# A change to a kernel

A Trainium2 kernel in raw Bass. Each change is traced through the code before it is run; then its result is given, and at the end why.

## The inputs

From the reference program:

~~~python
kernel_name = 'mk_seq_preln_d2_jaxref_r8_31c526'
~~~

The reference program's inputs, by name, type and shape:

~~~text
L0_attn_x: float32 [2, 1024, 128]
L0_attn_Wq: float32 [128, 128]
L0_attn_bq: float32 [128]
L0_attn_Wk: float32 [128, 128]
L0_attn_bk: float32 [128]
L0_attn_Wv: float32 [128, 128]
L0_attn_bv: float32 [128]
L0_attn_Wo: float32 [128, 128]
L0_attn_bo: float32 [128]
L0_ffn_w_gate: float32 [352, 128]
L0_ffn_w_up: float32 [352, 128]
L0_ffn_w_down: float32 [128, 352]
L1_attn_log_A: float32 [128, 32]
L1_attn_B_w: float32 [32, 128]
L1_attn_B_b: float32 [32]
L1_attn_C_w: float32 [32, 128]
L1_attn_C_b: float32 [32]
L1_attn_D_skip: float32 [128]
L1_attn_dt_w: float32 [128, 128]
L1_attn_dt_b: float32 [128]
L1_ffn_gate_w: float32 [128, 8]
L1_ffn_w1: float32 [8, 128, 512]
L1_ffn_b1: float32 [8, 512]
L1_ffn_w2: float32 [8, 512, 128]
L1_ffn_b2: float32 [8, 128]
~~~

## The kernel

This version passes the check below. Parts that the changes do not touch are left out, as marked.

~~~python
from contextlib import ExitStack
import numpy as np
import concourse.bass as bass
from concourse import mybir
F32 = mybir.dt.float32
BF16 = mybir.dt.bfloat16
F32R = mybir.dt.float32r
I32 = mybir.dt.int32
ALU = mybir.AluOpType
ACT = mybir.ActivationFunctionType
AX = mybir.AxisListType
P = 128
BATCH = 2
SEQ = 1024
TOKENS = BATCH * SEQ
D = 128
TILES = TOKENS // P
BANK = 512
CHUNKS = TOKENS // BANK
EPS = 1e-5
HEADS = 16
HD = D // HEADS
QUAD = 4
PASSES = BATCH * HEADS // QUAD
QC = QUAD * HD
KT = SEQ // P
PARTS = 3
PAIRED = ((0, 2), (0, 0), (0, 1), (1, 0), (1, 1), (2, 0))
COPIES = tuple(tuple(slice(r[0], r[-1] + 1, r[1] - r[0] if len(r) > 1 else 1) for r in
                     ([n for n, pair in enumerate(PAIRED) if pair[kind] == part] for part in range(PARTS))) for kind in range(2))
# ... lines 31 to 35 left out
STEPS = 2 * KT
MAX_TILES = 2
PASS_TILES = QUAD * KT
# ... lines 39 to 52 left out
EXPERTS = 8
HIDDEN = 512
HT = HIDDEN // P
UNITS = EXPERTS * CHUNKS
# ... lines 57 to 61 left out
def build_kernel(nc, i, out):
    ctx = ExitStack()
    def sb(name, shape, dt=F32):
        return ctx.enter_context(nc.sbuf_tensor(name, shape, dt))
    def sem(name):
        return ctx.enter_context(nc.semaphore(name))
    with ctx:
        ps = ctx.enter_context(nc.psum_tensor("ps", [P, 8, BANK], F32))
# ... lines 70 to 76 left out
        none_b = sb("none_b", [P, 2], BF16)
# ... lines 78 to 93 left out
        ssm_t = sb("ssm_t", [P, 3, D])
        b1t = sb("b1t", [P, EXPERTS * (HT + 1)])
        first = sb("first", [P, EXPERTS])
        phase = ExitStack()
        def sb(name, shape, dt=F32):
            return phase.enter_context(nc.sbuf_tensor(name, shape, dt))
        w4 = sb("w4", [P, 4, D])
# ... lines 101 to 107 stand in the diff
        qs, ks = ([pair[n] for pair in stacks] for n in range(2))
        qm, km = ([sb(f"{w}{n}", [P, 2, BANK], BF16) for n in range(SETS)] for w in ("qm", "km"))
        prob = sb("prob", [P, 8, BANK])
# ... lines 111 to 119 stand in the diff
        nmax_k = sb("nmax_k", [P, 2, 2, QUAD, 4])
        nmax_p = sb("nmax_p", [P, 32], BF16)
        nmax_t = sb("nmax_t", [P, 2, 32], BF16)
        o_sb = sb("o_sb", [P, 2, BANK])
        late = v[:].rearrange("p a k c -> p (a k c)")
        den = sb("den", [P, BATCH, HEADS * SEQ // P])
        rden = sq[:].rearrange("p (b t) c -> p b (t c)", b=BATCH)
# ... lines 127 to 148 left out
        dtb = sb("dtb", [P, 2, KT, D])
        dtxt = sb("dtxt", [P, BATCH, KT, D])
        bt = sb("bt", [P, BATCH, KT, NSTATE])
# ... lines 152 to 158 left out
        term = sb("term", [P, CHUNKS, BANK])
# ... lines 160 to 168 left out
        over("over_bt", BATCH * KT * NSTATE)
# ... lines 170 to 176 left out
        q_dram = nc.dram_tensor("q_dram", (PASSES, 2, len(PAIRED), QC, BANK), BF16, kind="Internal").ap()
        k_dram = nc.dram_tensor("k_dram", (PASSES, 2, len(PAIRED), QC, BANK), BF16, kind="Internal").ap()
        o_dram = nc.dram_tensor("o_dram", (PASSES, P, SEQ), F32, kind="Internal").ap()
        c_dram = nc.dram_tensor("c_dram", (EXPERTS, TOKENS), F32, kind="Internal").ap()
        s_dram = nc.dram_tensor("s_dram", (BATCH, NSTATE, SEQ), F32, kind="Internal").ap()
        r_dram = nc.dram_tensor("r_dram", (BATCH, HEADS, SEQ), F32, kind="Internal").ap()
        s_x = [sem(f"s_x{n}") for n in range(2)]
        s_w = sem("s_w")
        s_const = sem("s_const")
        s_centred = sem("s_centred")
        s_squared = sem("s_squared")
        s_var = sem("s_var")
        s_rstd = sem("s_rstd")
        s_normed = sem("s_normed")
        s_turned = sem("s_turned")
        s_xt = sem("s_xt")
        s_v1 = sem("s_v1")
        s_p1 = sem("s_p1")
# ... lines 195 to 201 stand in the diff
        s_part2 = sem("s_part2")
        s_part3 = sem("s_part3")
# ... lines 204 to 209 stand in the diff
        s_qk = [sem(f"s_qk{n}") for n in range(SETS)]
        s_qm = [sem(f"s_qm{n}") for n in range(SETS)]
        s_score = sem("s_score")
        s_max = sem("s_max")
        s_nmax = sem("s_nmax")
        s_nrow = [sem(f"s_nrow{n}") for n in range(2)]
        s_prow = [sem(f"s_prow{n}") for n in range(2)]
# ... lines 217 to 298 left out
        count = {"dve": 0, "pool": 0}
        def dve_step(ins):
            count["dve"] += 1
            ins.then_inc(s_v1, 1)
            nc.vector.wait_ge(s_v1, count["dve"])
        def pool_step(ins):
            count["pool"] += 1
            ins.then_inc(s_p1, 1)
            nc.gpsimd.wait_ge(s_p1, count["pool"])
        def bc(ap2, n):
            return ap2.unsqueeze(2).to_broadcast([ap2.shape[0], ap2.shape[1], n])
        PIECES = ((0, 0), (0, 1), (1, 1), (1, 0), (2, 0), (2, 1), (3, 0), (3, 1))
        def part(u, n):
            return parts[:, u, n] if u < 6 else num_b[:, (PARTS * (u - 6) + n) * BANK:(PARTS * (u - 6) + n + 1) * BANK]
# ... lines 313 to 316 left out
        def copies_of(u, part, group):
            c, kind = PIECES[u]
            dst = (q_dram, k_dram)[kind][4 * (c // 2) + group, c % 2, COPIES[kind][part]]
            src = part_rows(u, slice(QC * group, QC * (group + 1)))[:, part].unsqueeze(1)
            return dst.rearrange("n c t -> c n t"), src.to_broadcast([QC, dst.shape[0], BANK])
        def copy_to(u, copy, groups):
            c, kind = PIECES[u]
            dst = (q_dram, k_dram)[kind][4 * (c // 2) + groups.start:4 * (c // 2) + groups.stop, c % 2, copy]
            return dst, part_rows(u, slice(QC * groups.start, QC * groups.stop))[:, PAIRED[copy][kind]]
# ... lines 326 to 335 left out
        def unit_of(m):
            return FIRST_UNITS[m] if m < len(FIRST_UNITS) else divmod(m, CHUNKS)
# ... lines 338 to 348 left out
        def norm_dve_a(k, h, between=None):
            a, b = h * TILES // 2, (h + 1) * TILES // 2
            dve_step(nc.vector.tensor_reduce(stat[:, 0, a:b], x[:, a:b, :], AX.X, ALU.add))
# ... lines 352 to 355 left out
            nc.vector.scalar_tensor_tensor(xc[:, a:b, :], bc(stat[:, 0, a:b], D), -1.0 / D, x[:, a:b, :],
                                           ALU.mult, ALU.add).then_inc(s_centred, 1)
        def norm_dve_var(k, h):
            a, b = h * TILES // 2, (h + 1) * TILES // 2
            nc.vector.wait_ge(s_squared, 2 * k + h + 1 - 2 * (k >= 2))
            nc.vector.tensor_reduce(stat[:, 2, a:b], sq[:, a:b, :], AX.X, ALU.add).then_inc(s_var, 1)
        def norm_dve_scale(k, h):
# ... lines 363 to 366 left out
            nc.vector.tensor_tensor(xc[:, a:b, :], xc[:, a:b, :], bc(stat[:, 3, a:b], D),
                                    ALU.mult).then_inc(s_normed, 1)
        def norm_dve_mean(k, h):
            a, b = h * TILES // 2, (h + 1) * TILES // 2
            dve_step(nc.vector.tensor_reduce(stat[:, 0, a:b], x[:, a:b, :], AX.X, ALU.add))
            nc.vector.tensor_scalar(stat[:, 1, a:b], stat[:, 0, a:b], -1.0 / D, None, ALU.mult).then_inc(s_centred, 1)
# ... lines 373 to 381 left out
        def spread_act(k, h):
# ... lines 383 to 387 left out
            for t in range(a, b):
                ins = nc.scalar.activation(sq[:, t, :], x[:, t, :], ACT.Square, bias=stat[:, 1, t:t + 1],
                                           accum_out=stat[:, 2, t:t + 1])
            ins.then_inc(s_var, 1)
        def scale_act(k, h):
# ... lines 393 to 396 left out
            for t in range(a, b):
                ins = nc.scalar.activation(xc[:, t, :], x[:, t, :], ACT.Identity, scale=stat[:, 3, t:t + 1],
                                           bias=stat[:, 0, t:t + 1])
            ins.then_inc(s_normed, 1)
        def norm_pool(k, h):
# ... lines 402 to 406 left out
            pool_step(nc.gpsimd.tensor_scalar(stat[:, 3, a:b], stat[:, 2, a:b], 1.0 / D, EPS, ALU.mult, ALU.add))
            ins = nc.gpsimd.tensor_tensor(stat[:, 3, a:b], stat[:, 3, a:b], expo[:, a:b], ALU.pow)
            if (k, h) in ((1, 1), (2, 0)):
                pool_step(ins)
                ins = nc.gpsimd.tensor_tensor(stat[:, 0, a:b], stat[:, 1, a:b], stat[:, 3, a:b], ALU.mult)
            ins.then_inc(s_rstd, 1)
        def turn_pe(k, g, bank=None):
            bank = g if bank is None else bank
# ... lines 415 to 417 left out
            for j in range(4):
                mm = nc.tensor.transpose(ps[:, bank, j * P:(j + 1) * P], xc[:, 4 * g + j, :], ident[:])
            mm.then_inc(s_turned, 1)
        def turn_act(k, g, bank=None):
            bank = g if bank is None else bank
# ... lines 423 to 427 left out
            nc.scalar.activation(xt[:, g * BANK:(g + 1) * BANK], ps[:, bank, :], ACT.Copy).then_inc(s_xt, 1)
# ... lines 429 to 434 left out
        def quant(n, src, dst, ready, free=None, scaled=None, rounded=None, before_last=None):
# ... lines 436 to 442 left out
            dve_step(nc.vector.tensor_scalar(blk[:, 1], blk[:, 0], 1.0 / 6.0, 1e-12, ALU.mult, ALU.max))
            dve_step(nc.vector.reciprocal(blk[:, 2], blk[:, 1]))
            dve_step(nc.vector.scalar_tensor_tensor(blocks(q), blocks(src), -BELOW, bc(blk[:, 2], QB), ALU.mult, ALU.mult))
# ... lines 446 to 448 left out
                                             ALU.bitwise_and, ALU.bitwise_or))
            dve_step(nc.vector.scalar_tensor_tensor(q, e, HALF_STEP, q, ALU.add, ALU.add))
            if rounded:
                rounded()
            dve_step(nc.vector.scalar_tensor_tensor(q, e, HALF_STEP, q, ALU.add, ALU.subtract))
            if before_last:
                before_last()
# ... lines 456 to 463 stand in the diff
        HEAD_LOADS = 16 * 2 * 2
        STORES = 16 * PARTS
        @block.sync
        def _(sp):
            xv = i["L0_attn_x"].rearrange("b (t p) c -> p (b t) c", p=P)
            for h in range(2):
                sp.dma_start(x[:, 8 * h:8 * h + 8, :], xv[:, 8 * h:8 * h + 8, :]).then_inc(s_x[h], 16)
            sp.dma_start(ident[:], i["ident"]).then_inc(s_w, 16)
# ... lines 472 to 483 stand in the diff
                    src = i["L0_ffn_w_" + w]
                    sp.dma_start(wf[:, 3 * n * D:(3 * n + 2) * D].rearrange("p (t c) -> p t c", c=D),
                                 src[0:2 * P].rearrange("(t p) c -> p t c", p=P)).then_inc(s_wf, 16)
                    sp.dma_start(wf[0:FFN - 2 * P, (3 * n + 2) * D:(3 * n + 3) * D], src[2 * P:FFN]).then_inc(s_wf, 16)
                sp.dma_start(wf[:, 6 * D:WF], i["L0_ffn_w_down"]).then_inc(s_wf, 16)
            def load_scan_weights():
                col = lambda name: i["L1_attn_" + name].rearrange("(p o) -> p o", o=1)
# ... lines 491 to 493 left out
                for n in range(4):
                    rows = slice(NSTATE * n, NSTATE * (n + 1))
                    for m, w in enumerate("BC"):
# ... lines 497 to 505 left out
                for j in range(QUAD):
                    sp.dma_start(wo_late[32 * j:32 * j + HD], wt[STORED[1].stop + HD * j:STORED[1].stop + HD * (j + 1), 5, :]).then_inc(s_wo, 16)
            def store_part(u, part, group=0):
                sp.wait_ge((s_part1, s_part2, s_part3)[part], u + 1)
                sp.dma_start(*copies_of(u, part, group)).then_inc(s_parts_out[u], 16)
            def store_group(group):
                for u in range(CHUNKS):
                    for part in range(PARTS):
                        store_part(u, part, group)
            def group_stored(group):
                for u in range(CHUNKS):
                    sp.wait_ge(s_parts_out[u], STORES * (group + 1))
# ... lines 518 to 524 left out
            def load(it, p):
                for f in range(2):
                    load_stack(qs[p], q_dram, it, f, s_qk[p])
                    load_stack(ks[p], k_dram, it, f, s_qk[p])
# ... lines 529 to 536 left out
            for u, part in ((0, 0), (1, 0), (0, 1), (2, 0), (0, 2), (1, 1), (1, 2)):
                store_part(u, part)
# ... lines 539 to 543 left out
            load_stack(ks[0], k_dram, 0, 0, s_first)
            store_part(2, 2)
            for part in range(PARTS):
                store_part(3, part)
            sp.wait_ge(s_parts_out[2], STORES)
            load_stack(ks[0], k_dram, 0, 1, s_first)
            sp.wait_ge(s_parts_out[3], STORES)
            load_stack(qs[0], q_dram, 0, 1, s_second_half)
            store_group(1)
            store_maxima(0, 0, 0)
            group_stored(1)
            load_heads(1, 1, 0)
# ... lines 556 to 565 stand in the diff
                        load_heads(it + 2, (p + 2) % SETS, f)
                if more:
                    store_out(it, 0)
                if more:
                    store_maxima(it + 1, (p + 1) % SETS, 0)
                if meanwhile:
# ... lines 572 to 577 stand in the diff
            def load_out(b):
                sp.wait_ge(s_o_out[0], 16 * (4 * b + 4 - b + 1))
                sp.wait_ge(s_o_out[1], 16 * (4 * b + 4 - b + 1))
                rows = o_dram[4 * b:4 * b + 4 - b].rearrange("q (h r) t -> (q h) r t", r=32)
                sp.dma_start(den[STORED[b], b], rows[:, HD]).then_inc(s_od[b], 16)
                sp.dma_start(num[STORED[b], b * SEQ:(b + 1) * SEQ], rows[:, 0:HD]).then_inc(s_num, 16)
            def load_denominators(b):
# ... lines 585 to 587 left out
                sp.wait_ge(s_od[b], 32)
                sp.dma_start(rden[STORED[b], b], r_dram[b, 0:heads].unsqueeze(1).to_broadcast([heads, HD, SEQ])).then_inc(s_num, 16)
                sp.wait_ge(s_num, 32 * (b + 1))
                sp.sem_inc(s_ready, 1)
            def load_stored():
                load_out(1)
                load_denominators(1)
# ... lines 595 to 602 stand in the diff
            for it in range(PASSES):
                one_pass(it, it % SETS, it < PASSES - 1, it + SETS if it + SETS < PASSES else None,
                         {0: second_load, 1: second_batch, 2: load_ffn_weights, 3: load_scan_weights,
                          4: lambda: load_out(0), 5: lambda: load_denominators(0), 7: load_stored}.get(it))
            def load_expert(e, p):
                sp.dma_start(w12[p][:, 0], i["L1_ffn_w1"][bass.ds(e, 1)].rearrange("o c h -> c (o h)")).then_inc(s_w12[p], 16)
                sp.dma_start(w12[p][:, 1].rearrange("p (t c) -> p t c", c=D),
                             i["L1_ffn_w2"][bass.ds(e, 1)].rearrange("o (t p) c -> p (o t) c", p=P)).then_inc(s_w12[p], 16)
            def load_gate(e, p):
                sp.dma_start(gate[:, p], c_dram[bass.ds(e, 1)].to_broadcast([P, TOKENS])).then_inc(s_gate[p], 16)
# ... lines 613 to 618 left out
            def load_c(m):
                if m >= RING:
                    sp.wait_ge(s_hc, m - RING + 1)
                b, n = divmod(m, NSTATE)
                sp.dma_start(cbr[:, m % RING], s_dram[b, n:n + 1].to_broadcast([P, SEQ])).then_inc(s_c[m % RING], 16)
# ... lines 624 to 640 left out
            def load_half_gate(e, b):
                w = slice(b * SEQ, (b + 1) * SEQ)
                sp.dma_start(gate[:, e % 2, w], c_dram[e:e + 1, w].to_broadcast([P, SEQ])).then_inc(s_gate[e % 2], 16)
# ... lines 644 to 664 left out
            for c in range(CHUNKS):
                sp.wait_ge(s_final, c + 1)
                sp.dma_start(ov[:, 4 * c:4 * c + 4], x[:, 4 * c:4 * c + 4]).then_inc(s_out, 16)
            sp.wait_ge(s_out, 16 * CHUNKS)
        @block.gpsimd
        def _(pool):
            nc.gpsimd.memset(zero[:], 0.0)
            nc.gpsimd.memset(none_b[:], 0.0)
            nc.gpsimd.memset(wo_late[:], 0.0)
            nc.gpsimd.memset(ks[0][:], 1.0).then_inc(s_set[0], 1)
# ... lines 675 to 679 left out
            for n in range(SETS):
                ins = nc.gpsimd.memset(vq[n][:], 1.0)
            pool_step(ins)
            def third_part(u):
                b = u % 2
                pool.wait_ge(s_rest, u + 1)
                pool.wait_ge(s_part2, u + 1)
                nc.gpsimd.tensor_tensor(part(u, 2), rest[:, b], part(u, 1), ALU.subtract).then_inc(s_part3, 1)
            for u in range(2 * CHUNKS):
                b = u % 2
# ... lines 690 to 696 stand in the diff
                    third_part(u)
            def values(it, p):
                nc.gpsimd.tensor_copy(vq[p][:, :, :, 0:HD], v[:, bass.ds(it, 1)].rearrange(
                    "p o k (h d) -> p (o k) h d", d=HD)).then_inc(s_vq, 1)
            def store_maxima(it, p, half):
                pool.wait_ge(s_nmax, 2 * it + half + 1)
                for z in range(4):
                    pool.dma_start(maxima_rows(p, half, 1, z), nmax_t[32 * z + 16:32 * z + 32, half, :]).then_inc(s_prow[half], 16)
            def store_piece(u):
                pool.wait_ge(s_part1, u + 1)
# ... lines 707 to 710 left out
            pool.wait_ge(s_v, 4)
            for p in range(SETS):
                values(p, p)
            for n in range(1, SETS):
                nc.gpsimd.memset(ks[n][:], 1.0).then_inc(s_set[n], 1)
            store_maxima(0, 0, 0)
            for it in range(PASSES):
                if it < 2:
                    store_piece(CHUNKS + 2 * it)
                store_maxima(it, it % SETS, 1)
                if it < 2:
                    store_piece(CHUNKS + 2 * it + 1)
                if it + 1 < PASSES:
                    store_maxima(it + 1, (it + 1) % SETS, 0)
                if it + SETS < PASSES:
                    pool.wait_ge(s_pv, STEPS * (it + 1))
                    values(it + SETS, it % SETS)
# ... lines 728 to 731 left out
            def outflow(m):
# ... lines 733 to 736 left out
                nc.gpsimd.tensor_tensor(hc[:, m % RING], hst[:, m % RING], cbr[:, m % RING], ALU.mult).then_inc(s_hc, 1)
            def upper_weights(e):
# ... lines 739 to 742 left out
                nc.gpsimd.tensor_tensor(w12_h[e % 3][:], w12[p], zero[:].unsqueeze(2).to_broadcast([P, 2, HIDDEN]),
                                        ALU.subtract).then_inc(s_w_h, 1)
            def lower_weights(e):
                p = e % 2
                pool.wait_ge(s_w_h, e + 1)
                nc.gpsimd.tensor_tensor(w12_l[e % 3][:], w12[p], w12_h[e % 3][:].bitcast(F32), ALU.subtract).then_inc(s_w_l, 1)
# ... lines 749 to 769 left out
        def _(act):
            for h in range(2):
                norm_act(0, h)
            act.wait_ge(s_wt_ps, 1)
            nc.scalar.activation(wt[:, 0:4, :], ps[:, 4, :], ACT.Copy).then_inc(s_wt, 1)
            nc.scalar.activation(wt[:, 4:6, :], ps[:, 5, 0:2 * D], ACT.Copy).then_inc(s_wt, 1)
            nc.scalar.activation(bperm[:], ps[:, 5, 2 * D:2 * D + 4].rearrange("p (n k) -> p n k", k=2), ACT.Copy).then_inc(s_wt, 1)
# ... lines 777 to 788 stand in the diff
                    turn_act(0, 2)
                    turn_act(0, 3)
                if u % CHUNKS == CHUNKS - 1:
                    second_part(u)
            def one_pass(it, first, earlier, between={}):
                for s in range(STEPS):
                    if s in between:
# ... lines 796 to 805 left out
                    if s == KT:
# ... lines 807 to 809 left out
            def evacuate(it, half):
                act.wait_ge(s_pv, STEPS * it + KT * (half + 1))
                act.wait_ge(s_o_out[half], 16 * (it + 1))
                nc.scalar.activation(o_sb[:, half], ps[:, 7], ACT.Copy).then_inc(s_o, 1)
# ... lines 814 to 819 left out
            def turned_weights():
                act.wait_ge(s_wft_ps, 1)
                nc.scalar.activation(wgu_t[:], ps[:, 1:3, 0:FFN], ACT.Copy).then_inc(s_wft, 1)
                nc.scalar.activation(wd_t[:, 0:2], ps[:, 3, 0:2 * D].rearrange("p (t c) -> p t c", c=D), ACT.Copy).then_inc(s_wft, 1)
                nc.scalar.activation(wd_t[0:FFN - 2 * P, 2], ps[0:FFN - 2 * P, 3, 2 * D:3 * D], ACT.Copy).then_inc(s_wft, 1)
            def turned_x(g, bank):
                act.wait_ge(s_turned, 4 + g + 1)
                act.wait_ge(s_v_ps, 4)
                nc.scalar.activation(xt[:, g * BANK:(g + 1) * BANK], ps[:, bank, :], ACT.Copy).then_inc(s_xt, 1)
# ... lines 829 to 831 left out
            def turned_hidden(g):
                for j in range(3):
# ... lines 834 to 837 left out
                    nc.scalar.activation(hid_t[0:rows, j], ps[0:rows, 4 + j], ACT.Copy).then_inc(s_ht, 1)
            def evacuated(p):
                g, m = divmod(p, 2)
# ... lines 841 to 847 left out
                nc.scalar.activation(gu[:, g % 2, 1, w].rearrange("p (t c) -> p t c", c=FFN), ps[:, 2:4, 0:FFN],
                                     ACT.Copy).then_inc(s_silu, 1)
# ... lines 850 to 879 left out
            def first_parts(b):
                w = slice(b * SEQ, (b + 1) * SEQ)
                act.wait_ge(s_bc, BC_DONE[b])
                nc.scalar.activation(bcp[:, w], bc32[:, 0, w], ACT.Copy).then_inc(s_bp, 1)
# ... lines 884 to 888 left out
            def second_parts(b):
                w = slice(b * SEQ, (b + 1) * SEQ)
                act.wait_ge(s_rest3, b + 1)
                nc.scalar.activation(bcp[64:P, w], bc32[64:P, 0, w], ACT.Copy).then_inc(s_bp2, 1)
            def factors(m):
                b, n = divmod(m, NSTATE)
# ... lines 895 to 898 left out
            def turned_dtx(b, half):
                act.wait_ge(s_dxt_ps, 3 * b + half + 1)
                nc.scalar.activation(dtxt[:, b, 4 * half:4 * half + 4].rearrange("p k c -> p (k c)"), ps[:, 4 + half],
                                     ACT.Copy).then_inc(s_dxt, 1)
            def turned_b(b):
                act.wait_ge(s_dxt_ps, 3 * b + 3)
                nc.scalar.activation(bt[:, b].rearrange("p k n -> p (k n)"), ps[:, BT_BANK[b], 0:KT * NSTATE],
                                     ACT.Copy).then_inc(s_dxt, 1)
            def skipped(b):
                w = slice(b * SEQ, (b + 1) * SEQ)
                act.wait_ge(s_dt, 2 * b + 1)
                nc.scalar.activation(zt[:, w], xt[:, w], ACT.Copy, scale=cols[:, 3:4]).then_inc(s_skip, 1)
            def scaled(m):
                b, n = divmod(m, NSTATE)
# ... lines 913 to 916 left out
                for k in range(KT):
                    ins = nc.scalar.activation(dtb[:, t % 2, k], dtxt[:, b, k], ACT.Copy, scale=bt[:, b, k, n:n + 1])
                    if k % 4 == 3:
                        ins.then_inc(s_dtb, 1)
            act.wait_ge(s_dtw_ps, 1)
            nc.scalar.activation(ssm_t[:], ps[:, 0, 0:3 * D].rearrange("p (t c) -> p t c", c=D), ACT.Copy).then_inc(s_dtw, 1)
            nc.scalar.activation(b1t[:], ps[:, 0, 3 * D:3 * D + EXPERTS * (HT + 1)], ACT.Copy).then_inc(s_dtw, 1)
            nc.scalar.activation(sel_b[:], sel[:], ACT.Copy).then_inc(s_selb, 1)
# ... lines 925 to 958 left out
            def turn_and_round(g):
                turn_act(3, g, 4 + g % 2)
                nc.scalar.activation(xh[:, g * BANK:(g + 1) * BANK], ps[:, 4 + g % 2], ACT.Copy).then_inc(s_xh, 1)
# ... lines 962 to 964 left out
            def turned_gates(b):
                act.wait_ge(s_combt_ps, b + 1)
                nc.scalar.activation(comb_t[:, b * SEQ:(b + 1) * SEQ].rearrange("e (g t) -> e g t", t=BANK), ps[0:EXPERTS, 4:6],
                                     ACT.Copy).then_inc(s_combt, 1)
# ... lines 969 to 996 left out
            def unit(m, halfway=None):
                e, c = unit_of(m)
                act.wait_ge(s_l2, m + 1)
                for h in range(HT):
# ... lines 1001 to 1005 left out
                    if h % 2:
                        act.wait_ge(s_gelu, HT * (m + 1) + h + 1)
                        nc.scalar.activation(act_h[:, m % 2, h - 1:h + 1], act_t[:, m % 2, h - 1:h + 1],
                                             ACT.Copy).then_inc(s_act_h, 1)
# ... lines 1010 to 1018 left out
        def _(dve):
            nc.vector.memset(ps[:, 7], 0.0).then_inc(s_o, 1)
            nc.vector.memset(wf[:], 0.0).then_inc(s_wfz, 1)
            dve.wait_ge(s_x[0], 16)
            norm_dve_a(0, 0)
            dve.wait_ge(s_x[1], 16)
            norm_dve_a(0, 1, between=lambda: norm_dve_var(0, 0))
            norm_dve_scale(0, 0)
# ... lines 1027 to 1045 stand in the diff
                if u >= 2:
# ... lines 1047 to 1061 stand in the diff
                    for n in range(16):
                        u = 16 * half + n
                        qt, kk, pair = n // 4, n % 4 // 2, n % 2
                        dve.wait_ge(s_score, 32 * it + u + 1)
                        if whole:
                            nc.vector.tensor_reduce(nmax[:, half, n:n + 1], ps[:, 2 * pair:2 * pair + 2, :],
                                                    AX.XY, ALU.max, negate=True).then_inc(s_max, 1)
                        else:
# ... lines 1070 to 1083 left out
                    nc.vector.tensor_tensor(low, both, high, ALU.subtract).then_inc(s_mstep, 1)
# ... lines 1085 to 1094 left out
            def add_bias(b):
                for g in (2 * b, 2 * b + 1):
                    ins = nc.vector.tensor_tensor(x[:, 4 * g:4 * g + 4, :], x[:, 4 * g:4 * g + 4, :],
                                                  bo_all[:].unsqueeze(1).to_broadcast([P, 4, D]), ALU.add)
                dve_step(ins)
            def divide(b):
                w = slice(b * SEQ, (b + 1) * SEQ)
                dve.wait_ge(s_ready, b + 1)
                nc.vector.tensor_tensor(num[STORED[b], w], num[STORED[b], w], rden[STORED[b], b], ALU.mult).then_inc(s_att, 1)
            def divide_late(half):
# ... lines 1105 to 1115 left out
                dve_step(nc.vector.tensor_tensor(cells[:, :, 0:HD], cells[:, :, 0:HD], bc(cells[:, :, HD], HD), ALU.mult))
                nc.vector.transpose(late[:, half * BANK:(half + 1) * BANK], turned).then_inc(s_late, 1)
            def attention_out(b):
                for g in (2 * b, 2 * b + 1):
                    dve.wait_ge(s_y, g + 1)
                    nc.vector.tensor_tensor(x[:, 4 * g:4 * g + 4, :], x[:, 4 * g:4 * g + 4, :],
                                            ps[:, 4 * b + g % 2, :].rearrange("p (t c) -> p t c", c=D), ALU.add).then_inc(s_res, 1)
# ... lines 1123 to 1137 left out
            def hidden(g, halfway=None, multiplied=None, **order):
                for m in range(2):
# ... lines 1140 to 1144 left out
                    nc.vector.tensor_tensor(hid[:, g % 2, w], gu[:, g % 2, 0, w], gu[:, g % 2, 1, w],
                                            ALU.mult).then_inc(s_hid, 1)
# ... lines 1147 to 1149 left out
            def down(g):
                dve.wait_ge(s_down, g + 1)
                nc.vector.tensor_tensor(x[:, 4 * g:4 * g + 4, :], x[:, 4 * g:4 * g + 4, :],
                                        ps[:, 7].rearrange("p (t c) -> p t c", c=D), ALU.add).then_inc(s_res, 1)
# ... lines 1154 to 1164 left out
            def bc_projected(c):
                w = slice(c * BANK, (c + 1) * BANK)
                for n in range(1 + c // 2):
                    dve.wait_ge(s_zps, 3 * c + n + 2)
                    nc.vector.tensor_scalar(bc32[:, n, w], ps[:, (B_BANK, C_BANK)[n][c]], cols[:, 1 + n:2 + n], None, ALU.add).then_inc(s_bc, 1)
            def softplus_u(b):
# ... lines 1171 to 1174 left out
                nc.vector.tensor_scalar(grown(b), dt[:, w], 1.0, None, ALU.add).then_inc(s_u, 1)
            def b_rest(b):
                w = slice(b * SEQ, (b + 1) * SEQ)
                dve.wait_ge(s_bp, b + 1)
                nc.vector.tensor_tensor(bc32[64:P, 0, w], bc32[64:P, 0, w], bcp[64:P, w], ALU.subtract).then_inc(s_rest3, 1)
            def softplus_lost(b):
                w = slice(b * SEQ, (b + 1) * SEQ)
                dve.wait_ge(s_u, b + 1)
                nc.vector.scalar_tensor_tensor(dt[:, w], grown(b), 1.0, dt[:, w], ALU.subtract, ALU.subtract).then_inc(s_lost, 1)
                dve.wait_ge(s_lost, b + 1)
            def softplus_dt(b):
                w = slice(b * SEQ, (b + 1) * SEQ)
                dve.wait_ge(s_ln, b + 1)
                dve_step(nc.vector.tensor_tensor(logs(b), logs(b), dt[:, w], ALU.subtract))
                nc.vector.scalar_tensor_tensor(dt[:, w], zt[:, w], 0.0, logs(b), ALU.max, ALU.add).then_inc(s_dt, 1)
            def inflow_factor(b):
                w = slice(b * SEQ, (b + 1) * SEQ)
                dve.wait_ge(s_dt, 2 * b + 1)
                nc.vector.tensor_tensor(dtx[:, w], dt[:, w], xt[:, w], ALU.mult).then_inc(s_dt, 1)
            def b_lost(b):
                w = slice(b * SEQ, (b + 1) * SEQ)
                dve.wait_ge(s_bp2, b + 1)
                nc.vector.tensor_tensor(bcp[96:P, w], bc32[96:P, 0, w], bcp[96:P, w], ALU.subtract).then_inc(s_bp3, 1)
            def inflow(m):
# ... lines 1199 to 1202 left out
                nc.vector.tensor_tensor(inflow_ps(m), dtx[:, b * SEQ:(b + 1) * SEQ].rearrange("p (k t) -> p k t", k=2),
                                        inflow_ps(m), ALU.mult).then_inc(s_dbx, 1)
            def scan(m):
# ... lines 1206 to 1212 left out
                nc.vector.tensor_tensor_scan(hst[:, m % RING], abar[:, m % RING], inflow_ps(m).rearrange("p k t -> p (k t)"),
                                             0.0, ALU.mult, ALU.add).then_inc(s_scan, 1)
            def add_scanned(b):
                dve.wait_ge(s_y3, NSTATE * (b + 1))
                nc.vector.tensor_tensor(x_half(x, b), x_half(x, b), ps[:, 6:8].rearrange("p k t -> p (k t)"),
                                        ALU.add).then_inc(s_res, 1)
# ... lines 1219 to 1225 left out
            nc.vector.tensor_scalar(a_neg[:], a_neg[:], -1.0, None, ALU.mult).then_inc(s_a, 1)
# ... lines 1227 to 1250 left out
            def lower_x(c):
                w = slice(c * BANK, (c + 1) * BANK)
                dve.wait_ge(s_xh, c + 1)
                nc.vector.tensor_tensor(xl[:, w], ps[:, 4 + c % 2], xh[:, w].bitcast(F32), ALU.subtract).then_inc(s_xl, 1)
            def pick_two(b):
                t = slice(8 * b, 8 * b + 8)
                row = lambda n: bc(top[:, n, t], EXPERTS)
                order = first[:].unsqueeze(1).to_broadcast([P, 8, EXPERTS])
# ... lines 1259 to 1261 left out
                for n in range(2):
                    dve_step(nc.vector.tensor_reduce(top[:, n, t], left, AX.X, ALU.max))
                    dve_step(nc.vector.tensor_tensor(key[:, n, t], left, row(n), ALU.is_equal))
                    dve_step(nc.vector.tensor_tensor(key[:, n, t], key[:, n, t], order, ALU.mult))
                    dve_step(nc.vector.tensor_reduce(top[:, 6 + n, t], key[:, n, t], AX.X, ALU.max))
                    dve_step(nc.vector.tensor_tensor(is01[:, n, t], key[:, n, t], row(6 + n), ALU.is_equal))
                    if n == 0:
                        dve_step(nc.vector.scalar_tensor_tensor(comb[:, t], is01[:, 0, t], FAR_BELOW, lg[:, t], ALU.mult, ALU.add))
                        left = comb[:, t]
                nc.vector.tensor_tensor(top[:, 2, t], top[:, 1, t], top[:, 0, t], ALU.subtract).then_inc(s_diff, 1)
            def gates(b):
                t = slice(8 * b, 8 * b + 8)
                dve.wait_ge(s_ediff, b + 1)
                dve_step(nc.vector.tensor_scalar(top[:, 4, t], top[:, 3, t], 1.0, None, ALU.add))
                dve_step(nc.vector.reciprocal(top[:, 4, t], top[:, 4, t]))
                dve_step(nc.vector.tensor_tensor(top[:, 5, t], top[:, 3, t], top[:, 4, t], ALU.mult))
                for n in range(2):
                    ins = nc.vector.tensor_tensor(is01[:, n, t], is01[:, n, t], bc(top[:, 4 + n, t], EXPERTS), ALU.mult)
                dve_step(ins)
                nc.vector.tensor_tensor(comb[:, t], is01[:, 0, t], is01[:, 1, t], ALU.add).then_inc(s_comb, 1)
            for m in range(5, BATCH * NSTATE):
# ... lines 1283 to 1294 left out
                if m == 20:
                    dve_step(nc.vector.tensor_reduce(first[:], tri[:], AX.X, ALU.add))
                    dve_step(nc.vector.tensor_scalar(first[:], first[:], -1.0, float(EXPERTS), ALU.mult, ALU.add))
# ... lines 1298 to 1313 left out
            def second_parts(m):
                for h in (0, 2):
                    dve.wait_ge(s_act_h, 2 * m + h // 2 + 1)
                    nc.vector.tensor_tensor(act_l[:, m % 2, h:h + 2], act_t[:, m % 2, h:h + 2],
                                            act_h[:, m % 2, h:h + 2].bitcast(F32), ALU.subtract).then_inc(s_act_l, 1)
            def combine(m):
# ... lines 1320 to 1325 left out
                if e == EXPERTS - 1:
                    nc.vector.scalar_tensor_tensor(term[:, c], ps[:, 6 + m % 2], shift, gate[:, e % 2, w], ALU.add, ALU.mult).then_inc(s_moe, 1)
                    return
                if e == 0:
                    nc.vector.scalar_tensor_tensor(acc[:, w], ps[:, 6 + m % 2], shift, gate[:, 0, w], ALU.add, ALU.mult).then_inc(s_moe, 1)
                    return
                nc.vector.scalar_tensor_tensor(term[:, 0], ps[:, 6 + m % 2], shift, gate[:, e % 2, w], ALU.add, ALU.mult).then_inc(s_term, 1)
                dve.wait_ge(s_term, sum(unit_of(j)[0] > 0 for j in range(m + 1)))
                nc.vector.tensor_tensor(acc[:, w], acc[:, w], term[:, 0], ALU.add).then_inc(s_moe, 1)
            def add_experts(c):
                dve.wait_ge(s_back, c + 1)
                nc.vector.tensor_tensor(x[:, 4 * c:4 * c + 4, :], x[:, 4 * c:4 * c + 4, :],
                                        ps[:, BACK_BANK[c]].rearrange("p (t c) -> p t c", c=D), ALU.add).then_inc(s_final, 1)
# ... lines 1339 to 1343 left out
            nc.vector.tensor_tensor(hc[:, last % RING], hst[:, last % RING], cbr[:, last % RING], ALU.mult).then_inc(s_hc, 1)
# ... lines 1345 to 1363 left out
            for m in range(6, UNITS):
                second_parts(m)
                combine(m - 1)
            for c in range(2):
                add_experts(c)
            combine(UNITS - 1)
            for c in range(2, CHUNKS):
# ... lines 1371 to 1379 stand in the diff
            for n, (w, order) in enumerate(((0, 0), (0, 1), (1, 0), (1, 1), (2, 2), (3, 2))):
                nc.tensor.matmul(ps[:, 4 + n // 4, (n % 4) * D:(n % 4 + 1) * D], w4[:, w, :],
# ... lines 1382 to 1398 stand in the diff
                mm.then_inc(s_proj, 1)
            def project_values(g):
                pe.wait_ge(s_xt, g + 1)
                for j in range(4):
                    t = 4 * g + j
                    mm = nc.tensor.matmul(ps[:, g, j * P:(j + 1) * P], xt[:, t * P:(t + 1) * P], wt[:, 4, :],
                                          start=True, stop=True)
                mm.then_inc(s_v_ps, 1)
# ... lines 1407 to 1412 stand in the diff
            project_values(1)
            for u in range(CHUNKS, 2 * CHUNKS):
                project_in(u)
            project_values(2)
            project_values(3)
            def score_half(it, p, t, kk):
                half, h, q = t // 16, t % 16 // 4, t % 4
                if kk == 0 and not (isinstance(it, int) and it == 0 and t < 2):
                    pe.wait_ge(s_max, 32 * it + t - 1)
                mm = nc.tensor.matmul(ps[:, 2 * (t % 2) + kk], qs[p][side(h, PROD), half, h // 2, q * P:(q + 1) * P],
                                      ks[p][side(h, PROD), kk, h // 2, :], start=True, stop=True)
# ... lines 1424 to 1433 left out
            def tiles_ahead(it, p, s, more):
                for n in range(MAX_TILES):
                    t = LEAD + MAX_TILES * s + n
                    if t < PASS_TILES:
                        yield it, p, t
                    elif more:
                        yield it + 1, (p + 1) % SETS, t - PASS_TILES
            def one_pass(it, p, first, more, loads=None, between={}):
                for s in range(STEPS):
                    if s in between:
                        between[s]()
                    half, kt = divmod(s, KT)
# ... lines 1446 to 1448 left out
                    if more and LEAD + MAX_TILES * s == PASS_TILES:
# ... lines 1450 to 1453 left out
                    for j in range(QUAD):
# ... lines 1455 to 1457 left out
                        nc.tensor.matmul(ps[:, 4 + (first + n) % 3], ks[p][side(j), kt // 4, j // 2, kt % 4 * P:(kt % 4 + 1) * P],
# ... lines 1459 to 1474 left out
            def products(it, p, s):
                half, kt = divmod(s, KT)
# ... lines 1477 to 1481 left out
                for j in range(QUAD):
                    mm = nc.tensor.matmul(ps[32 * j:32 * j + VW, 7], vq[p][:, kt, j, :], prob[:, (4 * s + j) % 8],
                                          start=(kt == 0), stop=(kt == KT - 1))
                mm.then_inc(s_pv, 1)
            pe.wait_ge(s_first, 16 * 2 * 3)
            pe.wait_ge(s_v, 4)
            for t in range(LEAD):
                if t == PASS_TILES // 2:
# ... lines 1490 to 1495 stand in the diff
                pe.wait_ge(s_att, b + 1)
                if b:
                    pe.wait_ge(s_exp, 4 * STEPS * PASSES)
                    pe.wait_ge(s_wo, 16 * QUAD)
                for g in (2 * b, 2 * b + 1):
                    if b:
                        pe.wait_ge(s_late, g % 2 + 1)
                    for j in range(4):
                        t = 4 * g + j
                        mm = nc.tensor.matmul(ps[:, 4 * b + g % 2, j * P:(j + 1) * P], num[STORED[b], t * P:(t + 1) * P],
                                              wt[STORED[b], 5, :], start=True, stop=not b)
# ... lines 1507 to 1522 left out
            def turn_x(g, bank):
                for j in range(4):
                    mm = nc.tensor.transpose(ps[:, bank, j * P:(j + 1) * P], sq[:, 4 * g + j, :], ident[:])
# ... lines 1526 to 1588 left out
            def project(c):
                pe.wait_ge(s_xt, 8 + c // 2 * 2 + 2)
                for n, bank in enumerate((Z_BANK[c], B_BANK[c], C_BANK[c])):
# ... lines 1592 to 1600 left out
                    nc.tensor.matmul(ps[:, bank], ssm_t[:, n], xt[:, c * BANK:(c + 1) * BANK],
# ... lines 1602 to 1614 left out
            def fill(m):
                b, n = divmod(m, NSTATE)
                if m >= 2:
                    pe.wait_ge(s_scan, m - 1)
                if turned(m):
                    t = turned_before(m)
                    for k in range(KT):
# ... lines 1622 to 1625 left out
                else:
                    pick = sel_b[:, n:n + 1].to_broadcast([P, P])
# ... lines 1628 to 1638 left out
            def turn_b(b):
                if b:
                    pe.wait_ge(s_dxt, 3 * b + 1)
                for k in range(KT):
# ... lines 1643 to 1645 left out
            def clear_total(b):
                if b:
                    pe.wait_ge(s_res, 8 + b)
                for k in range(2):
                    nc.tensor.matmul(ps[:, 6 + k], none_b[:, 0:1].to_broadcast([P, P]), bcp[:, b * SEQ + k * BANK:b * SEQ + (k + 1) * BANK],
                                     start=True, stop=False)
            def total(m):
                b, n = divmod(m, NSTATE)
                pe.wait_ge(s_hc, m + 1)
                if n == 0:
                    clear_total(b)
                    pe.wait_ge(s_skip, b + 1)
                    for k in range(KT):
                        nc.tensor.matmul(ps[:, 6 + k // 4, k % 4 * P:(k % 4 + 1) * P], zt[:, b * SEQ + k * P:b * SEQ + (k + 1) * P], ident[:],
                                         start=False, stop=False, is_transpose=True)
                for k in range(KT):
# ... lines 1662 to 1689 left out
            for m in range(LAG, BATCH * NSTATE):
# ... lines 1691 to 1693 left out
                if m == LAG:
                    pe.wait_ge(s_z, CHUNKS)
# ... lines 1696 to 1735 left out
            def turn_acc(c):
                pe.wait_ge(s_moe, 2 + UNITS - 2 * CHUNKS + c + 1)
                if c >= 2:
                    pe.wait_ge(s_gelu, HT * UNITS + c - 1)
                nc.tensor.matmul(ps[:, BACK_BANK[c]], none_b[:, 0:1].to_broadcast([P, P]), bcp[:, 0:BANK], start=True, stop=False)
# ... lines 1741 to 1743 left out
            def turn_term(c):
                pe.wait_ge(s_moe, 2 + UNITS - CHUNKS + c + 1)
# ... lines 1746 to 1778 left out
def constants():
# ... lines 1780 to 1785 left out
    perm = np.zeros((2, P, P), f32)
    perm[0, order, np.arange(P)] = 1
    perm[1, order ^ 1, np.arange(P)] = 1
    sel = np.zeros((P, NSTATE), f32)
    for part in (0, 64, 96):
        sel[part + np.arange(NSTATE), np.arange(NSTATE)] = 1
    tri = np.tril(np.ones((EXPERTS, EXPERTS), f32), -1)
    return {
        "ident": np.eye(P, dtype=f32),
        "perm": perm,
# ... lines 1796 to 1798 left out
        "sin": np.tile(np.sin(ang) * sign, (HEADS, 1)).astype(f32)[order],
    }
def kernel(**inputs):
# ... lines 1802 to 1805 left out
    for name, a in {**inputs, **constants()}.items():
        a = np.ascontiguousarray(a)
        arrays["in_" + name] = a
        aps[name] = nc.dram_tensor("in_" + name, a.shape, mybir.dt.from_np(a.dtype), kind="ExternalInput").ap()
    out = nc.dram_tensor("out_x", (BATCH, SEQ, D), F32, kind="ExternalOutput").ap()
# ... lines 1811 to 1813 left out
~~~

## The check

Each version is built for the chip and then run in the instruction-level simulator with its race detector on. The run must end, and the outputs must be finite and agree with the reference within bounds. A version can fail by a data race, a semaphore race, a deadlock, NaN or inf, wrong values, a read of memory that it has not written, or a refusal by the build. The simulator fills memory that was never written with NaN and refuses most reads of bytes that still belong to an earlier tile.

## Change 1, to the kernel above

~~~diff
--- before.py
+++ after.py
@@ -101,7 +101,7 @@
         perm = sb("perm", [P, 2, P])
         cos = sb("cos", [P, SEQ])
         sin = sb("sin", [P, SEQ])
-        rot = sb("rot", [P, 2, 3, BANK])
+        rot = sb("rot", [P, 2, 2, BANK])
         rest = sb("rest", [P, 2, BANK])
         parts = sb("parts", [P, 6, PARTS, BANK], BF16)
         stacks = [[sb(f"{w}{n}", [P, 2, QUAD // 2, BANK], BF16) for w in ("qs", "ks")] for n in reversed(range(SETS))][::-1]
@@ -111,9 +111,8 @@
         vq = [sb(f"vq{n}", [P, KT, QUAD, VW]) for n in range(SETS)]
         v = sb("v", [P, PASSES, KT, QC])
         wt = sb("wt", [P, 6, D])
-        bqk = sb("bqk", [P, 2])
+        bqkv = sb("bqkv", [P, 3])
         bperm = sb("bperm", [P, 2, 2])
-        bv_all = sb("bv_all", [P, D])
         bo_all = sb("bo_all", [P, D])
         wo_late = sb("wo_late", [P, D])
         nmax = sb("nmax", [P, 2, 16])
@@ -195,7 +194,7 @@
         s_wt_ps = sem("s_wt_ps")
         s_wt = sem("s_wt")
         s_proj = sem("s_proj")
-        s_rope_read = sem("s_rope_read")
+        s_turned_rope = sem("s_turned_rope")
         s_rope = sem("s_rope")
         s_part1 = sem("s_part1")
         s_rest = sem("s_rest")
@@ -204,6 +203,8 @@
         s_parts_out = [sem(f"s_parts_out{n}") for n in range(2 * CHUNKS)]
         s_v_ps = sem("s_v_ps")
         s_v = sem("s_v")
+        s_bvo = sem("s_bvo")
+        s_bo = sem("s_bo")
         s_set = [sem(f"s_set{n}") for n in range(SETS)]
         s_first = sem("s_first")
         s_second_half = sem("s_second_half")
@@ -456,8 +457,8 @@
             if free:
                 nc.vector.wait_ge(*free)
             nc.vector.tensor_tensor(blocks(dst), blocks(q), bc(blk[:, 1], QB), ALU.mult).then_inc(s_quant, 1)
-        N_W = 8
-        N_CONST = 4
+        N_W = 9
+        N_CONST = 3
         N_W34 = 3 + 16 + 6
         STORED = (slice(0, P), slice(0, 3 * P // 4))
         LOADS = 16 * 2 * 2 * 2
@@ -472,12 +473,11 @@
             for n, w in enumerate(("Wq", "Wk", "Wv", "Wo")):
                 sp.dma_start(w4[:, n, :], i["L0_attn_" + w]).then_inc(s_w, 16)
             sp.dma_start(perm[:], i["perm"].rearrange("n p c -> p n c")).then_inc(s_w, 16)
-            for n, b in enumerate(("bq", "bk")):
-                sp.dma_start(bqk[:, n:n + 1], i["L0_attn_" + b].rearrange("(p o) -> p o", o=1)).then_inc(s_w, 16)
+            for n, b in enumerate(("bq", "bk", "bv")):
+                sp.dma_start(bqkv[:, n:n + 1], i["L0_attn_" + b].rearrange("(p o) -> p o", o=1)).then_inc(s_w, 16)
             sp.dma_start(cos[:], i["cos"]).then_inc(s_const, 16)
             sp.dma_start(sin[:], i["sin"]).then_inc(s_const, 16)
-            for b, t in (("bv", bv_all), ("bo", bo_all)):
-                sp.dma_start(t[:], i["L0_attn_" + b].rearrange("(o c) -> o c", o=1).to_broadcast([P, D])).then_inc(s_const, 16)
+            sp.dma_start(bo_all[:], i["L0_attn_bo"].rearrange("(o c) -> o c", o=1).to_broadcast([P, D])).then_inc(s_const, 16)
             def load_ffn_weights():
                 sp.wait_ge(s_wfz, 1)
                 for n, w in enumerate(("gate", "up")):
@@ -556,10 +556,11 @@
             load_heads(1, 1, 1)
             sp.wait_ge(s_set[1], 1)
             load(1, 1)
+            store_group(2)
             def one_pass(it, p, more, again=None, meanwhile=None):
                 store_maxima(it, p, 1)
                 if it == 0:
-                    store_group(2)
+                    store_group(3)
                     group_stored(2)
                 if it + 2 < PASSES:
                     for f in range(2):
@@ -572,6 +573,8 @@
                     meanwhile()
                 if more:
                     store_out(it, 1)
+                if it == 0:
+                    group_stored(3)
                 if again is not None:
                     sp.wait_ge(s_pv, STEPS * (it + 1))
                     load(again, p)
@@ -595,8 +598,6 @@
             def second_load():
                 sp.wait_ge(s_set[2], 1)
                 load(2, 2)
-                store_group(3)
-                group_stored(3)
             def second_batch():
                 for u in range(CHUNKS, 2 * CHUNKS):
                     sp.wait_ge(s_parts_out[u], 2 * STORES)
@@ -690,7 +691,7 @@
                 pool.wait_ge(s_part1, u + 1)
                 if u >= 2:
                     pool.wait_ge(s_part3, u - 1)
-                nc.gpsimd.tensor_tensor(rest[:, b], rot[:, b, 2], part(u, 0), ALU.subtract).then_inc(s_rest, 1)
+                nc.gpsimd.tensor_tensor(rest[:, b], rot[:, b, 1], part(u, 0), ALU.subtract).then_inc(s_rest, 1)
                 if u % CHUNKS:
                     third_part(u - 1)
                 if u % CHUNKS == CHUNKS - 1:
@@ -777,12 +778,20 @@
             def second_part(u):
                 act.wait_ge(s_rest, u + 1)
                 nc.scalar.activation(part(u, 1), rest[:, u % 2], ACT.Copy).then_inc(s_part2, 1)
+            def values(g):
+                b, k0 = divmod(4 * g, KT)
+                act.wait_ge(s_v_ps, g + 1)
+                nc.scalar.activation(v[:, 4 * b:4 * b + 4, k0:k0 + 4, :].rearrange("p q j c -> p j q c"),
+                                     ps[:, g, :].rearrange("p (j q c) -> p j q c", j=4, c=QC), ACT.Copy).then_inc(s_v, 1)
             turn_act(0, 0)
             turn_act(0, 1)
             for u in range(2 * CHUNKS):
                 b = u % 2
+                if u in (CHUNKS, 2 * CHUNKS - 1):
+                    values(0 if u == CHUNKS else 2)
+                    values(1 if u == CHUNKS else 3)
                 act.wait_ge(s_rope, u + 1)
-                nc.scalar.activation(part(u, 0), rot[:, b, 2], ACT.Copy).then_inc(s_part1, 1)
+                nc.scalar.activation(part(u, 0), rot[:, b, 1], ACT.Copy).then_inc(s_part1, 1)
                 if u % CHUNKS:
                     second_part(u - 1)
                 if u == 2:
@@ -1027,19 +1036,10 @@
             norm_dve_var(0, 1)
             dve.wait_ge(s_const, 16 * N_CONST)
             dve.wait_ge(s_wt, 3)
-            def values(g):
-                b, k0 = divmod(4 * g, KT)
-                dve.wait_ge(s_v_ps, g + 1)
-                for j in range(4):
-                    ins = nc.vector.tensor_tensor(v[:, 4 * b:4 * b + 4, k0 + j, :],
-                                                  ps[:, g, j * P:(j + 1) * P].rearrange("p (q c) -> p q c", c=QC),
-                                                  bv_all[:].rearrange("p (q c) -> p q c", c=QC), ALU.add)
-                ins.then_inc(s_v, 1)
+            dve.wait_ge(s_bvo, 1)
+            nc.vector.tensor_tensor(bo_all[:], bo_all[:], ps[:, 3, 0:D], ALU.add).then_inc(s_bo, 1)
             for u in range(2 * CHUNKS):
                 c, kind = PIECES[u]
-                if u == CHUNKS:
-                    values(0)
-                    values(1)
                 b = u % 2
                 t0 = (c % 2) * BANK
                 dve.wait_ge(s_proj, u + 1)
@@ -1047,15 +1047,12 @@
                     dve.wait_ge(s_rest, u - 1)
                 nc.vector.scalar_tensor_tensor(rot[:, b, 0], ps[:, 4 + 2 * b], bperm[:, 0, kind:kind + 1],
                                                cos[:, t0:t0 + BANK], ALU.add, ALU.mult)
-                ins = nc.vector.scalar_tensor_tensor(rot[:, b, 1], ps[:, 5 + 2 * b], bperm[:, 1, kind:kind + 1],
-                                                     sin[:, t0:t0 + BANK], ALU.add, ALU.mult)
-                ins.then_inc(s_rope_read, 1)
-                dve.wait_ge(s_rope_read, u + 1)
-                nc.vector.tensor_tensor(rot[:, b, 2], rot[:, b, 0], rot[:, b, 1], ALU.add).then_inc(s_rope, 1)
+                nc.vector.scalar_tensor_tensor(ps[:, 5 + 2 * b], ps[:, 5 + 2 * b], bperm[:, 1, kind:kind + 1],
+                                               sin[:, t0:t0 + BANK], ALU.add, ALU.mult).then_inc(s_turned_rope, 1)
+                dve.wait_ge(s_turned_rope, u + 1)
+                nc.vector.tensor_tensor(rot[:, b, 1], rot[:, b, 0], ps[:, 5 + 2 * b], ALU.add).then_inc(s_rope, 1)
                 if u == 0:
                     norm_dve_scale(0, 1)
-            values(2)
-            values(3)
             def maxima(it):
                 whole = isinstance(it, int) and it == 0
                 for half in range(2):
@@ -1371,9 +1368,9 @@
                 add_experts(c)
         @block.tensor
         def _(pe):
-            def keep_running(count):
+            def keep_running(count, bank=3):
                 for n in range(count):
-                    nc.tensor.matmul(ps[:, 3], none_b[:, 0:1].to_broadcast([P, P]), ks[0][:, 0, 0], start=True, stop=True)
+                    nc.tensor.matmul(ps[:, bank], none_b[:, 0:1].to_broadcast([P, P]), ks[0][:, 0, 0], start=True, stop=True)
             pe.wait_ge(s_set[0], 1)
             keep_running(14)
             pe.wait_ge(s_w, 16 * N_W)
@@ -1382,17 +1379,18 @@
                                  ident[:] if order == 2 else perm[:, order],
                                  start=True, stop=True, is_transpose=True)
             for n in range(2):
-                mm = nc.tensor.matmul(ps[:, 5, 2 * D + 2 * n:2 * D + 2 * n + 2], perm[:, n], bqk[:], start=True, stop=True)
+                mm = nc.tensor.matmul(ps[:, 5, 2 * D + 2 * n:2 * D + 2 * n + 2], perm[:, n], bqkv[:, 0:2], start=True, stop=True)
             mm.then_inc(s_wt_ps, 1)
             keep_running(10)
             turn_pe(0, 0)
             turn_pe(0, 1)
             pe.wait_ge(s_wt, 3)
+            nc.tensor.matmul(ps[:, 3, 0:D], bqkv[:, 2:3].to_broadcast([P, P]), wt[:, 5, :], start=True, stop=True).then_inc(s_bvo, 1)
             def project_in(u):
                 c, kind = PIECES[u]
                 pe.wait_ge(s_xt, c + 1)
                 if u >= 2:
-                    pe.wait_ge(s_rope_read, u - 1)
+                    pe.wait_ge(s_rope, u - 1)
                 for n in range(2):
                     mm = nc.tensor.matmul(ps[:, 4 + 2 * (u % 2) + n], wt[:, 2 * kind + n, :],
                                           xt[:, c * BANK:(c + 1) * BANK], start=True, stop=True)
@@ -1407,6 +1405,7 @@
             for u in range(CHUNKS - 1):
                 project_in(u)
             turn_pe(0, 2)
+            pe.wait_ge(s_bo, 1)
             turn_pe(0, 3)
             project_in(CHUNKS - 1)
             project_values(0)
@@ -1490,6 +1489,8 @@
                     pe.wait_ge(s_second_half, 32)
                 score_half(0, 0, t, 0)
                 score_half(0, 0, t, 1)
+                if t >= PASS_TILES // 2:
+                    keep_running(1, 4)
             for it in range(PASSES - 1):
                 one_pass(it, it % SETS, 4 * STEPS * it, True, it // SETS + 1)
             def project_out(b):
~~~

### Trace

1. Hunks in order.
 - `rot` shrinks from [P,2,3,BANK] to [P,2,2,BANK].
 - `bqk` becomes `bqkv` [P,3] and `bv_all` goes.
 - `s_rope_read` becomes `s_turned_rope`; `s_bvo` and `s_bo` are new.
 - `N_W` 9 and `N_CONST` 3, with the DMAs to match.
 - Sync: `store_group(2)` moves ahead of pass 0, `store_group(3)` goes inside pass 0, `group_stored(3)` goes near its end, and `second_load` loses both.
 - Pool and ACT read `rot[:, b, 1]`; `values` moves from DVE to ACT.
 - DVE adds PSUM bank 3 to `bo_all`; the rope's second product goes in place into bank 5+2b.
 - PE: `keep_running` takes a bank, a bias matmul goes to bank 3, `project_in` waits on `s_rope`, `turn_pe(0, 3)` waits on `s_bo`, and the score lead gets `keep_running(1, 4)`.

2. Constants. `s_w` gets ident 1, weights 4, perm 1, biases 3, which is 9. `s_const` gets cos, sin, bo, which is 3. Both agree. Space falls by about 4.5 KiB, so no sum is needed. The later-phase layout and `over` are left out.

3. Is the algebra right? The probabilities of a row sum to one after division, so bv can leave v and arrive as bv times Wo. `wt[:, 5, :]` is the transpose of w4[:, 3] with `ident`, so its rows are channels in natural order, as `project_out` uses them. The matmul with `bqkv[:, 2:3].to_broadcast([P, P])` gives sum_k bv[k]·wt[k,5,n] on every partition. `add_bias` later adds `bo_all`. `bperm` still takes columns 0:2. The values are right.

4. Bank 3. PE has passed `s_wt` 3 when it issues the bias matmul. DVE waits `s_bvo` 1, reads bank 3 and increments `s_bo`. The next printed PE writer of bank 3 is `turn_pe(0, 3)`, behind `pe.wait_ge(s_bo, 1)`. No `keep_running` stands between. For the DVE read of `bo_all` in `add_bias`, PE issues `project_in(3)` after that wait, and DVE waits `s_proj` 4, so the write is complete by then. Could DVE block here? Beyond `s_wt` 3, which DVE itself waits for first, the matmul needs only `turn_pe(0, 0)` and `(0, 1)`, fed by `norm_dve_scale(0, 0)`, which is earlier on DVE. No cycle.

5. Rope in place. Unit u=0 uses banks 4 and 5, u=1 banks 6 and 7, u=2 banks 4 and 5 again. The product has one PSUM input, an SBUF `sin` and an fp32 output. The add has one PSUM input and `rot[:, b, 0]`. The Trainium skill's PSUM page permits one PSUM tensor input and 4-byte writes. The add follows `dve.wait_ge(s_turned_rope, u + 1)`. PE rewrites the banks at u+2 only after `s_rope` >= u+1, so the add has read them. `rot[:, b, 1]` is rewritten after `s_rest` >= u-1, and Pool reached that after `s_part1`, so both its readers are done.

6. `values` on ACT. g=0..3 give (b,k0) = (0,0), (0,4), (1,0), (1,4). Both sides are [P,4,4,32], three free dims, and input order j,q,c matches the permuted output. It reads bank g after `s_v_ps` g+1. At u=4 it needs `project_values(0)` and `(1)`, which follow `project_in(3)`, needing `s_rope` 2. At u=7 it needs `project_values(2)` and `(3)`, behind `project_in(7)`, which needs `s_rope` 6; ACT had passed `s_rope` 7 at u=6. `s_xt` 4 was made at u=2. No deadlock.

7. `s_v` 4 used to follow all rope work on DVE; now unit 7 may still hold banks 6 and 7. Who writes them next? Pass 0 does, but a tile t>=2 in the lead waits `s_max`, whose first increment follows unit 7 on DVE. `keep_running(1, 4)` starts at t>=16, after several such waits, and bank 4 is free. Its operand `ks[0]` is behind `s_first` 96. This closes.

8. Stores by hand. `STORES` is 16·3 = 48. For unit u<4, groups 0 and 1 bring `s_parts_out[u]` to 96, and `group_stored(1)` waits for 96 with nothing newer issued. Now `store_group(2)` is issued, with increments 97 to 144. After `load_heads(1, 1, 1)` came the loads, and no wait on these semaphores is printed before pass 0. Pass 0 runs `store_maxima(0, 0, 1)` and then `store_group(3)`, three more DMAs per unit on the same `s_parts_out[u]`, 145 to 192. Only then does `group_stored(2)` wait for 48·3 = 144.

9. Can that 144 come from other increments? The six DMAs of groups 2 and 3 may be in flight together. Each adds 16 in parts as its engines finish. The Trainium skill's DMA page says completion is not FIFO per issuing engine, and that a wait at the first total can pass on the second DMA's early completions. So 96 plus part of group 2 plus part of group 3 can reach 144.
 Does something else hold group 3 back? `store_part` waits only `s_part1`, `s_part2`, `s_part3` at u+1, long met by the group 0 stores. The intervening `store_maxima` body is left out, but it can at most order the maxima; no printed wait covers `s_parts_out`.

10. What rests on that wait? `load_heads(it + 2, ...)` with it=0 reads pass 2 of `q_dram` and `k_dram`, which group 2 writes. That is a possible DRAM read of unfinished stores, a consequence of the ambiguous wait. In the old order group 3 was issued in `second_load`, after `group_stored(2)` had returned, so the wait was exact.

11. `group_stored(3)` waits 192, the whole total for u<4, which is exact, and it stands before pass 3 loads at it=1. Units 4..7 keep their own semaphores.

12. Weighing. The arithmetic, operands, banks and ACT order close. The one open fault is `group_stored(2)` meeting 144 with group 3's increments on the same semaphores. The ambiguity at the wait is met before the loads that depend on it, so a semaphore race is forecast, with a DRAM data race behind it. A pass remains possible only if the detector orders stores of one queue.

Verdict before the run: it fails with a semaphore race (chance of passing: 23 in 100).

### Result

The version failed with a semaphore race.

~~~text
SemaphoreRace: SP (I-204) waits for semaphore $122 s_parts_out0 >= 144, which can be met by SP (I-150) (incremented it to 112), SP (I-152) (incremented it to 128), SP (I-154) (incremented it to 144) and also by SP (I-179) (incremented it to 160), SP (I-181) (incremented it to 176), SP (I-183) (incremented it to 192): on hardware the wait may pass after either.
~~~

## Trying a fix

Steps 8 and 9 found it. I-204 is `group_stored(2)` on unit 0, waiting for 144. I-150, I-152 and I-154 are group 2's stores; I-179, I-181 and I-183 are group 3's, reaching 192. The wait must return before `store_group(3)` issues.

~~~diff
--- before.py
+++ after.py
@@ -561,6 +561,6 @@
                 store_maxima(it, p, 1)
                 if it == 0:
+                    group_stored(2)
                     store_group(3)
-                    group_stored(2)
                 if it + 2 < PASSES:
                     for f in range(2):
~~~

With the swap, only increments up to 144 are issued when each unit's wait for 144 runs, and group 3 then brings 192 for the exact wait of `group_stored(3)`. Counts and space stay as they were, and the stores need only parts made long before, so no cycle appears. The remaining risk is a fault that the early stop hid, in the in-place rope, the moved `values` or the left-out later layout; steps 4 to 7 speak against the first two. Chance of passing: 84 in 100.

The patched version passed the check.

The run confirms that no printed or hidden fault stops the check once `group_stored(2)` comes first; the patched version was not run on a chip. The patch cures the fault. It gives up issuing group 3's stores ahead of that wait, but keeps them in pass 0. The try's "must return before `store_group(3)` issues" is too strong: a separate semaphore for group 3 would also make the wait exact. The other hunks were not tested alone.

## Why change 1 failed

For equal DMA increments such as these, one that a wait does not count is safe only when it is ordered after the wait or after the increments that the wait counted. Group 3's were ordered after neither: SP issued them before `group_stored(2)`, and by the Trainium skill's DMA page completion is not FIFO per issuing engine. Before the change, `second_load` issued group 3 only after `group_stored(2)` had returned in pass 0.

On a chip. A chip could be harmed (not run). The wait can pass while a group 2 store is still in flight, and later loads of pass 2, such as `load_heads(it + 2, ...)` with it=0, likely read stale rows of `q_dram` or `k_dram`. The bodies of `load_heads` and `load_stack` are left out.

The trace in hindsight. The forecast was right. Steps 8 and 9 decided it, and the message repeats their totals.

Step 9 noted that the body of `store_maxima` is left out; the message settles that it does not separate the two groups. Step 10 read `load_heads` without its body, so the DRAM race behind the wait stays likely. Step 11 speaks of the pass 3 loads at it=1; `load(again, p)` at it=0, printed just after `group_stored(3)`, is behind the exact wait for 192 as well. The pass of the patched version shows that the check found nothing in the rope, bias and `values` edits that steps 3 to 7 closed.

To carry over. When DMA stores are moved earlier past a wait on a semaphore that they also increment, add up every increment already issued at that wait. If the sum exceeds the awaited value, the wait proves that the earlier stores landed only where the extra increments are ordered after the ones it counts.
